# Start-up constants handshake split over two semaphores in a two-layer graph kernel (pre-LayerNorm, adjacency products, row-normalised aggregation)

A Trainium2 kernel in raw Bass, reviewed for correctness before it was run.

## The reference

~~~python
import numpy as np
import jax
import jax.numpy as jnp
def _softmax(x, axis=-1):
    return jax.nn.softmax(x, axis=axis)
def _gelu(x):
    return jax.nn.gelu(x, approximate=True)
def _silu(x):
    return jax.nn.silu(x)
def _sigmoid(x):
    return jax.nn.sigmoid(x)
def _layernorm(x, axis=-1, eps=1e-05):
    m = jnp.mean(x, axis=axis, keepdims=True)
    v = jnp.var(x, axis=axis, keepdims=True)
    return (x - m) / jnp.sqrt(v + eps)
def _scatter_add(tgt, idx, src, axis=0):
    return tgt.at[idx].add(src)
def _segment_sum(src, seg, n):
    return jax.ops.segment_sum(src, seg, n)
kernel_name = 'mk_adj_preln_d2_adj_r2_517814'
def setup_inputs(seed: int=0):
    np.random.seed(seed)
    _w = jnp.asarray
    def _rec_inputs():
        import jax
        import jax.numpy as jnp
        _gk = jax.random.key(seed)
        x = 0.0001732 + 1 * jax.random.normal(jax.random.fold_in(_gk, 1), (5120, 64), jnp.float32)
        _a = jax.random.bernoulli(jax.random.fold_in(_gk, 2), 0.0015625, (5120, 5120))
        _af = _a.astype(jnp.float32)
        _af = _af * jax.random.uniform(jax.random.fold_in(_gk, 3), (5120, 5120), jnp.float32, 0.05, 0.02)
        adj = _af
        return (x, adj)
    x, adj = _rec_inputs()
    def _L0_gnn_setup():
        import jax, jax.numpy as jnp
        import numpy as np
        N_USERS = 2048
        N_ITEMS = 3072
        EMB = 64
        LN_EPS = 1e-05
        key = jax.random.key(seed)
        ks = jax.random.split(key, 10)
        N = N_USERS + N_ITEMS
        ego = jax.random.normal(ks[0], (N, EMB), jnp.float32)
        adj = (jax.random.uniform(ks[1], (N, N), jnp.float32) < 0.01).astype(jnp.float32) * 0.02
        xav = float(np.sqrt(6.0 / (EMB + EMB)))
        W_u = jax.random.uniform(ks[2], (EMB, EMB), jnp.float32, -xav, xav)
        W_i = jax.random.uniform(ks[3], (EMB, EMB), jnp.float32, -xav, xav)
        diag_u = jax.random.uniform(ks[4], (N_USERS,), jnp.float32, 0.99, 1.01)
        diag_i = jax.random.uniform(ks[5], (N_ITEMS,), jnp.float32, 0.99, 1.01)
        par_u = jax.random.uniform(ks[6], (2,), jnp.float32, 0.0, 0.99)
        par_i = jax.random.uniform(ks[7], (2,), jnp.float32, 0.0, 0.99)
        ln_gamma = jnp.ones((EMB,), jnp.float32)
        ln_beta = jnp.zeros((EMB,), jnp.float32)
        return {'ego_embeddings': ego, 'adj': adj, 'W_u': W_u, 'diag_u': diag_u, 'par_u': par_u, 'W_i': W_i, 'diag_i': diag_i, 'par_i': par_i, 'ln_gamma': ln_gamma, 'ln_beta': ln_beta}
    _L0_gnn_all = _L0_gnn_setup()
    _L0_gnn_in = {k: v for k, v in _L0_gnn_all.items() if k in ('W_u', 'diag_u', 'par_u', 'W_i', 'diag_i', 'par_i', 'ln_gamma', 'ln_beta')}
    del _L0_gnn_all
    def _L1_gnn_setup():
        import jax, jax.numpy as jnp
        import numpy as np
        N = 8192
        F = 64
        O = 64
        key = jax.random.key(seed)
        k1, k2, k3 = jax.random.split(key, 3)
        features = jax.random.normal(k1, (N, F), dtype=jnp.float32)
        adj = jax.random.uniform(k2, (N, N), dtype=jnp.float32)
        W = jax.random.normal(k3, (O, 2 * F), dtype=jnp.float32)
        return {'features': features, 'adj': adj, 'W': W}
    _L1_gnn_all = _L1_gnn_setup()
    _L1_gnn_in = {k: v for k, v in _L1_gnn_all.items() if k in ('W',)}
    del _L1_gnn_all
    return {'x': x, 'adj': adj, 'L0_gnn_W_u': _L0_gnn_in['W_u'], 'L0_gnn_diag_u': _L0_gnn_in['diag_u'], 'L0_gnn_par_u': _L0_gnn_in['par_u'], 'L0_gnn_W_i': _L0_gnn_in['W_i'], 'L0_gnn_diag_i': _L0_gnn_in['diag_i'], 'L0_gnn_par_i': _L0_gnn_in['par_i'], 'L0_gnn_ln_gamma': _L0_gnn_in['ln_gamma'], 'L0_gnn_ln_beta': _L0_gnn_in['ln_beta'], 'L1_gnn_W': _L1_gnn_in['W']}
def reference(x, adj, L0_gnn_W_u, L0_gnn_diag_u, L0_gnn_par_u, L0_gnn_W_i, L0_gnn_diag_i, L0_gnn_par_i, L0_gnn_ln_gamma, L0_gnn_ln_beta, L1_gnn_W):
    import jax
    import jax.numpy as jnp
    def _L0_gnn_ref(ego_embeddings, adj, W_u, diag_u, par_u, W_i, diag_i, par_i, ln_gamma, ln_beta):
        import jax, jax.numpy as jnp
        import numpy as np
        N_USERS = 2048
        N_ITEMS = 3072
        EMB = 64
        LN_EPS = 1e-05
        nu = diag_u.shape[0]
        res = ego_embeddings
        ego_u = ego_embeddings[:nu]
        ego_i = ego_embeddings[nu:]
        u = par_u[0] * par_u[1] * (diag_u[:, None] * ego_u @ W_u) + ego_u
        i = par_i[0] * par_i[1] * (diag_i[:, None] * ego_i @ W_i) + ego_i
        e = jnp.concatenate([u, i], axis=0)
        h = adj @ (adj.T @ e)
        mu = jnp.mean(h, axis=-1, keepdims=True)
        var = jnp.var(h, axis=-1, keepdims=True)
        out = (h - mu) * jax.lax.rsqrt(var + LN_EPS) * ln_gamma + ln_beta + res
        return out
    def _L1_gnn_ref(features, adj, W):
        import jax, jax.numpy as jnp
        import numpy as np
        N = 8192
        F = 64
        O = 64
        deg = jnp.sum(adj, axis=1, keepdims=True)
        neigh = adj @ features / (deg + 1.0)
        data = jnp.concatenate([features, neigh], axis=-1)
        return data @ W.T
    h = jnp.maximum(_layernorm(x, axis=-1), 0.0)
    x = x + _L0_gnn_ref(h, adj, L0_gnn_W_u, L0_gnn_diag_u, L0_gnn_par_u, L0_gnn_W_i, L0_gnn_diag_i, L0_gnn_par_i, L0_gnn_ln_gamma, L0_gnn_ln_beta)
    h = jnp.maximum(_layernorm(x, axis=-1), 0.0)
    x = x + _L1_gnn_ref(h, adj, L1_gnn_W)
    return x
_drawn_inputs = setup_inputs
def setup_inputs(seed=0):
    import zlib
    import numpy as np
    out = dict(_drawn_inputs(seed))
    spreads = {'L0_gnn_ln_gamma': (1.0, 0.2), 'L0_gnn_ln_beta': (0.0, 0.1)}
    factors = {}
    for name, (base, spread) in spreads.items():
        noise = np.random.default_rng([zlib.crc32(name.encode()), seed]).standard_normal(out[name].shape)
        drawn = base * np.exp(spread * noise) if base else spread * noise
        out[name] = jnp.asarray(drawn.astype(out[name].dtype))
    for name, factor in factors.items():
        out[name] = (out[name] * factor).astype(out[name].dtype)
    return out
~~~

## The kernel before

This version failed with a semaphore race:

~~~text
SemaphoreRace: Activation (I-3750) waits for semaphore $112 consts >= 4, which can be met by Pool (I-1052) (incremented it to 1), DVE (I-4309) (incremented it to 2), Pool (I-1053) (incremented it to 3), DVE (I-4310) (incremented it to 4) and also by Pool (I-1052) (incremented it to 1), DVE (I-4309) (incremented it to 2), Pool (I-1053) (incremented it to 3), Pool (I-1055) (incremented it to 5): on hardware the wait may pass after either.
~~~

~~~python
from contextlib import ExitStack
import concourse.bass as bass
from concourse import mybir
F32 = mybir.dt.float32
BF16 = mybir.dt.bfloat16
ALU = mybir.AluOpType
ACT = mybir.ActivationFunctionType
AX = mybir.AxisListType
P = 128
N = 5120
D = 64
EPS = 1e-5
NT = N // P
W = 512
CB = W // P
NBLK = N // W
KR = CB
KN = NT - KR
QS = (N - W) // 4
LAST = N - W
BANK = 512
G = BANK // D
NG = NT // G
AG = 2
ASLOTS = 5
BG = 2
BSLOTS = 4
BT = 4
OG = 8
SMALL = 16
EARLY = 8
N_USERS = 2048
KU = (N_USERS - QS) // 32
ORDER = [NG - 1] + list(range(NG - 1))
assert NT % (AG * ASLOTS) == 0 and KN % BT == 0 and 4 * BT % (BG * BSLOTS) == 0 and KN * 32 == QS
def early_after(k):
    return (k - 8) // 4 if k >= 8 and k % 4 == 0 else None
def build(nc, x, adj, W_u, diag_u, par_u, W_i, diag_i, par_i, gamma, beta, W1, out):
    with ExitStack() as ctx:
        def sb(name, shape, dt=F32):
            return ctx.enter_context(nc.sbuf_tensor(name, shape, dt))
        def sem(name):
            return ctx.enter_context(nc.semaphore(name))
        kept = sb("kept", [P, NT, CB, P])
        xr = sb("xr", [P, NT, D])
        eg = sb("eg", [P, NT, D])
        anat = sb("anat", [P, ASLOTS * AG, W])
        bnat = sb("bnat", [P, BSLOTS * BG, QS])
        bT = sb("bT", [P, 2, KN, P])
        tsb = sb("tsb", [P, CB, D])
        ident = sb("ident", [P, P])
        zeros = sb("zeros", [P, BANK], BF16)
        degp = sb("degp", [P, NT, NBLK])
        deg = sb("deg", [P, NT])
        deg1 = sb("deg1", [P, NT])
        rdeg = sb("rdeg", [P, NT])
        dtab = sb("dtab", [NT, 2, P])
        coef = sb("coef", [P, 2, NT])
        par = sb("par", [P, 2, 2])
        parp = sb("parp", [P, 2])
        wui = sb("wui", [P, D])
        wst = sb("wst", [P, 4, P])
        wbd = sb("wbd", [P, 4, D])
        gam = sb("gam", [P, D])
        bet = sb("bet", [P, D])
        eps = sb("eps", [P, 1])
        fT = sb("fT", [P, G // 2, P])
        st = sb("st", [P, 2, G, 6])
        mv = sb("mv", [P, 4, G, 2])
        sd = sb("sd", [P, 4, G])
        rs = sb("rs", [P, 4, G])
        nm = sb("nm", [P, 2, G])
        h0 = bT[:, 0, 0:NT // 2, :].rearrange("p a (b d) -> p (a b) d", b=2)
        h2 = bT[:, 1, 0:G, :].rearrange("p g (s d) -> p g s d", s=2)
        hT = bT[:, 1, G:2 * G, :]
        ps = ctx.enter_context(nc.psum_tensor("ps", [P, 8 * BANK], F32))
        TBANK, TR = NG, NG + 1
        def bank(b, n=BANK):
            return ps[:, b * BANK:b * BANK + n]
        hacc = ps[:, 0:NG * BANK].rearrange("p (k d) -> p k d", d=D)
        tacc = bank(TBANK, CB * D).rearrange("p (c d) -> p c d", d=D)
        def nacc(k):
            at = (k % NG) * BANK + (k // NG) * D
            return ps[:, at:at + D] if isinstance(k, int) else ps[:, bass.ds(at, D)]
        x_landed = sem("x_landed")
        small_landed = sem("small_landed")
        a_landed = [sem(f"a_landed{s}") for s in range(ASLOTS)]
        b_landed = [sem(f"b_landed{s}") for s in range(BSLOTS)]
        out_stored = sem("out_stored")
        consts = sem("consts")
        tabs_T = sem("tabs_T")
        tabs = sem("tabs")
        vec = sem("vec")
        pool_own = sem("pool_own")
        h0_var = sem("h0_var")
        h0_sd = sem("h0_sd")
        h0_rs = sem("h0_rs")
        h0_ready = sem("h0_ready")
        h2_ready = sem("h2_ready")
        h2_T = sem("h2_T")
        hT_ready = sem("hT_ready")
        hw_done = sem("hw_done")
        e_ready = sem("e_ready")
        deg_summed = sem("deg_summed")
        t_done = sem("t_done")
        t_ready = sem("t_ready")
        a2_done = sem("a2_done")
        tile_T = sem("tile_T")
        tile_kept = sem("tile_kept")
        h_done = sem("h_done")
        h_copied = sem("h_copied")
        hn_var = sem("hn_var")
        hn_sd = sem("hn_sd")
        hn_ready = sem("hn_ready")
        x2_ready = sem("x2_ready")
        x2_var = sem("x2_var")
        x2_sd = sem("x2_sd")
        x2_rs = sem("x2_rs")
        f_ready = sem("f_ready")
        f_T = sem("f_T")
        fT_ready = sem("fT_ready")
        y_done = sem("y_done")
        y_added = sem("y_added")
        g_ready = sem("g_ready")
        unit_T = sem("unit_T")
        row_done = sem("row_done")
        row_final = sem("row_final")
        xrb_ready = sem("xrb_ready")
        block = ctx.enter_context(nc.Block())
        def a_landed_count(i, k):
            return (i * (NT // (AG * ASLOTS)) + k // (AG * ASLOTS) + 1) * 64
        @block.sync
        def _(sp):
            for q in range(4):
                sp.dma_start(xr[32 * q:32 * q + 32, 0:KN, :],
                             x[q * QS:(q + 1) * QS, :].rearrange("(k r) d -> r k d", r=32)).then_inc(x_landed, 16)
            sp.dma_start(xr[:, KN:NT, :], x[LAST:N, :].rearrange("(k p) d -> p k d", p=P)).then_inc(x_landed, 16)
            def load_a(i, k, c0):
                n = i * NT + k
                s, y = k // AG % ASLOTS, k % (AG * ASLOTS)
                if not (isinstance(i, int) and n < AG * ASLOTS):
                    freed = n - AG * ASLOTS + AG
                    sp.wait_ge(tile_T, freed)
                    sp.wait_ge(deg_summed, freed)
                for q in (0, 2, 1, 3):
                    if k < KN:
                        src = adj[q * QS + 32 * k:q * QS + 32 * (k + AG), c0].rearrange("(y r) c -> r y c", r=32)
                    else:
                        src = adj[LAST + (k - KN) * P:LAST + (k - KN + AG) * P, c0].rearrange(
                            "(y q r) c -> q r y c", q=4, r=32)[q]
                    sp.dma_start(anat[32 * q:32 * q + 32, y:y + AG, :], src).then_inc(a_landed[s], 16)
            def load_b(i, u, last=False):
                j, R = u // 4, u % 4
                s, y = u // BG % BSLOTS, u % (BG * BSLOTS)
                for q in (0, 2, 1, 3):
                    cols = slice(q * QS, (q + 1) * QS)
                    if last:
                        r0 = LAST + j * P + 32 * R
                        src = adj[r0:r0 + BG * 32, cols].rearrange("(R r) c -> r R c", r=32)
                    else:
                        src = adj[0:LAST, cols].rearrange("(R k r) c -> k r R c", R=4, r=32)[
                            bass.ds(i * BT + j, 1), :, R:R + BG, :].rearrange("k r R c -> (k r) R c")
                    sp.dma_start(bnat[32 * q:32 * q + 32, y:y + BG, :], src).then_inc(b_landed[s], 16)
            for k in range(0, NT, AG):
                load_a(0, k, slice(0, W))
            with sp.Fori(1, NBLK - 1) as i:
                for k in range(0, NT, AG):
                    load_a(i, k, bass.ds(i * W, W))
            for k in range(0, NT, AG):
                load_a(NBLK - 1, k, slice(LAST, N))
                u = early_after(k)
                if u is not None and u % BG == 0:
                    load_b(0, u)
            for u in range(EARLY, 4 * BT, BG):
                sp.wait_ge(unit_T, u - BSLOTS * BG + BG)
                load_b(0, u)
            with sp.Fori(1, KN // BT) as i:
                for u in range(0, 4 * BT, BG):
                    sp.wait_ge(unit_T, i * (4 * BT) + (u - BSLOTS * BG + BG))
                    load_b(i, u)
            for u in range(0, 4 * BT, BG):
                sp.wait_ge(unit_T, KN * 4 + u - BSLOTS * BG + BG)
                load_b(KN // BT, u, last=True)
        @block.gpsimd
        def _(pool):
            nc.gpsimd.memset(ident[:], 0.0).then_inc(pool_own, 1)
            nc.gpsimd.memset(zeros[:], 0.0).then_inc(consts, 1)
            nc.gpsimd.memset(eps[:], EPS).then_inc(consts, 1)
            pool.wait_ge(pool_own, 1)
            nc.gpsimd.affine_select(out=ident[:], in_=ident[:], compare_op=ALU.not_equal, fill=1.0, base=0,
                                    pattern=[[-1, P]], channel_multiplier=1).then_inc(consts, 1)
            own = 1
            pool.wait_ge(tabs, 2)
            pool.wait_ge(small_landed, 16 * SMALL)
            for g in range(NG):
                ks = slice(g * G, g * G + G)
                pool.wait_ge(h0_ready, g + 1)
                if g >= 1:
                    pool.wait_ge(h2_T, g)
                for s in range(2):
                    nc.gpsimd.tensor_tensor(h2[:, :, s, :], h0[:, ks, :],
                                            coef[:, s, ks].unsqueeze(2).to_broadcast([P, G, D]),
                                            ALU.mult).then_inc(h2_ready, 1)
            for g in range(NG):
                ks = slice(g * G, g * G + G)
                nc.gpsimd.tensor_tensor(xr[:, ks, :], xr[:, ks, :], h0[:, ks, :], ALU.add).then_inc(pool_own, 1)
                own += 1
                pool.wait_ge(pool_own, own)
                nc.gpsimd.tensor_tensor(xr[:, ks, :], xr[:, ks, :], bet[:].unsqueeze(1).to_broadcast([P, G, D]),
                                        ALU.add).then_inc(xrb_ready, 1)
            pool.wait_ge(xrb_ready, NG)
            for c, g in enumerate(ORDER):
                ks = slice(g * G, g * G + G)
                pool.wait_ge(hn_ready, c + 1)
                nc.gpsimd.tensor_tensor(eg[:, ks, :], eg[:, ks, :], gam[:].unsqueeze(1).to_broadcast([P, G, D]),
                                        ALU.mult).then_inc(pool_own, 1)
                own += 1
                pool.wait_ge(pool_own, own)
                nc.gpsimd.tensor_tensor(xr[:, ks, :], xr[:, ks, :], eg[:, ks, :], ALU.add).then_inc(x2_ready, 1)
        @block.tensor
        def _(pe):
            pe.wait_ge(consts, 5)
            pe.wait_ge(small_landed, 16 * SMALL)
            for s in range(2):
                nc.tensor.transpose(bank(0)[:, s * NT:(s + 1) * NT], dtab[:, s, :], ident[0:NT, 0:NT])
            for s in range(4):
                mm = nc.tensor.transpose(bank(1)[:, s * P:(s + 1) * P], wst[:, s, :], ident[:])
            mm.then_inc(tabs_T, 1)
            def e_group(g):
                pe.wait_ge(h2_ready, 2 * g + 2)
                if g == 0:
                    pe.wait_ge(tabs, 2)
                if g >= 1:
                    pe.wait_ge(hT_ready, 2 * g)
                for y in range(G):
                    mm = nc.tensor.transpose(ps[:, y * P:(y + 1) * P], h2[:, y, :, :], ident[:])
                mm.then_inc(h2_T, 1)
                pe.wait_ge(hT_ready, 2 * g + 2)
                if g >= 1:
                    pe.wait_ge(e_ready, g)
                for y in range(G):
                    mm = nc.tensor.matmul(bank(2)[:, y * D:(y + 1) * D], hT[:, y, :], wui[:], start=True, stop=True)
                mm.then_inc(hw_done, 1)
            def product_t(i, k):
                n = i * NT + k
                pe.wait_ge(a_landed[k // AG % ASLOTS], a_landed_count(i, k))
                if k == 0 and not (isinstance(i, int) and i == 0):
                    pe.wait_ge(t_ready, i)
                for c in range(CB):
                    mm = nc.tensor.matmul(tacc[:, c, :], anat[:, k % (AG * ASLOTS), c * P:(c + 1) * P], eg[:, k, :],
                                          start=(k == 0 and c == 0), stop=(k == NT - 1), skip_group_check=True)
                if k == NT - 1:
                    mm.then_inc(t_done, 1)
            def product_h(i, k):
                pe.wait_ge(tile_kept, i * NT + k + 1)
                if k == 0:
                    pe.wait_ge(t_ready, i + 1)
                for c in range(CB):
                    mm = nc.tensor.matmul(hacc[:, k, :], kept[:, k, c, :], tsb[:, c, :],
                                          start=False, stop=False, skip_group_check=True)
                return mm
            def transposes(i, k):
                n = i * NT + k
                if not (isinstance(i, int) and n < 2):
                    pe.wait_ge(tile_kept, n - 1)
                for c in range(CB):
                    mm = nc.tensor.transpose(bank(TR + k % 2)[:, c * P:(c + 1) * P],
                                             anat[:, k % (AG * ASLOTS), c * P:(c + 1) * P], ident[:])
                mm.then_inc(tile_T, 1)
            def block_steps(i):
                for k in range(NT - 2):
                    product_t(i, k)
                    product_h(i - 1, k)
                    transposes(i, k)
                product_t(i, NT - 2)
                product_t(i, NT - 1)
                product_h(i - 1, NT - 2)
                product_h(i - 1, NT - 1).then_inc(a2_done, 1)
                transposes(i, NT - 2)
                transposes(i, NT - 1)
            e_group(0)
            for k in range(NT):
                if k % G == 0:
                    pe.wait_ge(e_ready, k // G + 1)
                product_t(0, k)
                transposes(0, k)
                if k % G == 3 and k // G + 1 < NG:
                    e_group(k // G + 1)
            for b in range(NG):
                nc.tensor.matmul(bank(b), zeros[:, 0:P], zeros[:], start=True, stop=False, skip_group_check=True)
            with pe.Fori(1, NBLK - 1) as i:
                block_steps(i)
            block_steps(NBLK - 1)
            pe.wait_ge(t_ready, NBLK)
            for g in ORDER:
                for k in range(g * G, g * G + G):
                    mm = product_h(NBLK - 1, k)
                mm.then_inc(h_done, 1)
            def g_group(c):
                g = ORDER[c]
                pe.wait_ge(f_ready, c + 1)
                if c >= 1:
                    pe.wait_ge(fT_ready, c)
                for y in range(0, G, 2):
                    mm = nc.tensor.transpose(bank(TR)[:, y * D:y * D + P], eg[:, g * G + y:g * G + y + 2, :], ident[:])
                mm.then_inc(f_T, 1)
            def gw_group(c):
                pe.wait_ge(fT_ready, c + 1)
                if c >= 1:
                    pe.wait_ge(y_added, c)
                    pe.wait_ge(g_ready, c)
                for y in range(G):
                    nc.tensor.matmul(bank(TR + 1)[:, y * D:(y + 1) * D], fT[:, y // 2, :], wbd[:, y % 2, :],
                                     start=True, stop=True)
                for y in range(G):
                    mm = nc.tensor.matmul(bank(TBANK)[:, y * D:(y + 1) * D], fT[:, y // 2, :], wbd[:, 2 + y % 2, :],
                                          start=True, stop=True)
                mm.then_inc(y_done, 1)
            def kept_share(k):
                for c in range(CB):
                    nc.tensor.matmul(nacc(k), kept[:, k, c, :], eg[:, KN + c, :],
                                     start=(k < NG and c == 0), stop=False, skip_group_check=True)
            for c in range(NG):
                g_group(c)
                gw_group(c)
                if c == 0:
                    pe.wait_ge(h_copied, NG)
                    pe.wait_ge(g_ready, 1)
                if c >= 1:
                    for k in range((c - 1) * 10, c * 10):
                        kept_share(k)
            pe.wait_ge(g_ready, NG)
            with pe.Fori(0, NT // BT) as i:
                for j in range(BT):
                    k = i * BT + j
                    pe.wait_ge(unit_T, k * 4 + 4)
                    for kk in range(KN):
                        mm = nc.tensor.matmul(nacc(k), bT[:, j % 2, kk, :], eg[:, kk, :],
                                              start=False, stop=(kk == KN - 1), skip_group_check=True)
                    mm.then_inc(row_done, 1)
        @block.scalar
        def _(act):
            def small(dst, src):
                act.dma_start(dst, src).then_inc(small_landed, 16)
            act.wait_ge(consts, 4)
            small(dtab[0:KN, 0, 0:32], diag_u[0:QS].rearrange("(k r) -> k r", r=32))
            small(dtab[0:KU, 0, 32:64], diag_u[QS:N_USERS].rearrange("(k r) -> k r", r=32))
            small(dtab[KU:KN, 1, 32:64], diag_i[0:2 * QS - N_USERS].rearrange("(k r) -> k r", r=32))
            for q in (2, 3):
                small(dtab[0:KN, 1, 32 * q:32 * q + 32],
                      diag_i[q * QS - N_USERS:(q + 1) * QS - N_USERS].rearrange("(k r) -> k r", r=32))
            small(dtab[KN:NT, 1, :], diag_i[LAST - N_USERS:].rearrange("(k p) -> k p", p=P))
            small(par[:, 0, :], par_u.partition_broadcast(P))
            small(par[:, 1, :], par_i.partition_broadcast(P))
            small(wui[0:D, :], W_u)
            small(wui[D:P, :], W_i)
            for s in range(2):
                small(wst[0:D, 2 * s, 0:D], W1[:, s * D:(s + 1) * D])
                small(wst[0:D, 2 * s + 1, D:P], W1[:, s * D:(s + 1) * D])
            small(gam[:], gamma.partition_broadcast(P))
            small(bet[:], beta.partition_broadcast(P))
            def h0_std(g):
                act.wait_ge(h0_var, g + 1)
                nc.scalar.activation(sd[:, g % 2, :], mv[:, g % 2, :, 1], ACT.Sqrt, bias=eps[:]).then_inc(h0_sd, 1)
            def h0_relu(g):
                act.wait_ge(h0_rs, g + 1)
                for y in range(G):
                    a = nc.scalar.activation(h0[:, g * G + y, :], xr[:, g * G + y, :], ACT.Relu,
                                             bias=nm[:, g % 2, y:y + 1], scale=rs[:, g % 2, y:y + 1])
                a.then_inc(h0_ready, 1)
            def hT_copy(g):
                act.wait_ge(h2_T, g + 1)
                if g >= 1:
                    act.wait_ge(hw_done, g)
                for s in range(2):
                    nc.scalar.copy(hT[:, s * (G // 2):(s + 1) * (G // 2), :],
                                   bank(s).rearrange("p (y r) -> p y r", r=P)).then_inc(hT_ready, 1)
            def keep(i, k):
                act.wait_ge(tile_T, i * NT + k + 1)
                nc.scalar.copy(kept[:, k, :, :], bank(TR + k % 2).rearrange("p (c r) -> p c r", r=P)
                               ).then_inc(tile_kept, 1)
            def copy_t(i, first=False):
                act.wait_ge(t_done, i + 1)
                if not first:
                    act.wait_ge(a2_done, i)
                nc.scalar.copy(tsb[:], tacc).then_inc(t_ready, 1)
            act.wait_ge(consts, 5)
            h0_std(0)
            h0_relu(0)
            h0_std(1)
            hT_copy(0)
            h0_relu(1)
            for k in range(NT):
                keep(0, k)
                if k % G == 3:
                    g = k // G + 1
                    if g < NG:
                        hT_copy(g)
                    if g + 1 < NG:
                        h0_std(g + 1)
                        h0_relu(g + 1)
            copy_t(0, first=True)
            with act.Fori(1, NBLK - 1) as i:
                for k in range(NT - 2):
                    keep(i, k)
                copy_t(i)
                keep(i, NT - 2)
                keep(i, NT - 1)
            for k in range(NT - 2):
                keep(NBLK - 1, k)
            copy_t(NBLK - 1)
            keep(NBLK - 1, NT - 2)
            keep(NBLK - 1, NT - 1)
            for c, g in enumerate(ORDER):
                act.wait_ge(h_done, c + 1)
                nc.scalar.copy(eg[:, g * G:(g + 1) * G, :], hacc[:, g * G:(g + 1) * G, :]).then_inc(h_copied, 1)
            def std(c, which, have, give):
                act.wait_ge(have, c + 1)
                nc.scalar.activation(sd[:, which, :], mv[:, which, :, 1], ACT.Sqrt, bias=eps[:]).then_inc(give, 1)
            for s in range(NG + 4):
                if s < NG:
                    std(s, s % 2, hn_var, hn_sd)
                c = s - 2
                if 0 <= c < NG:
                    std(c, 2 + c % 2, x2_var, x2_sd)
                    act.wait_ge(x2_rs, c + 1)
                    g = ORDER[c]
                    for y in range(G):
                        a = nc.scalar.activation(eg[:, g * G + y, :], xr[:, g * G + y, :], ACT.Relu,
                                                 bias=nm[:, c % 2, y:y + 1], scale=rs[:, 2 + c % 2, y:y + 1])
                    a.then_inc(f_ready, 1)
                c = s - 2
                if 0 <= c < NG:
                    act.wait_ge(f_T, c + 1)
                    if c >= 1:
                        act.wait_ge(y_done, c)
                    nc.scalar.copy(fT[:], bank(TR).rearrange("p (y r) -> p y r", r=P)).then_inc(fT_ready, 1)
                c = s - 3
                if 0 <= c < NG:
                    g = ORDER[c]
                    act.wait_ge(y_done, c + 1)
                    nc.scalar.copy(eg[:, g * G:(g + 1) * G, :],
                                   bank(TBANK).rearrange("p (y d) -> p y d", d=D)).then_inc(g_ready, 1)
            for k in range(0, KN, OG):
                m = min(OG, KN - k)
                act.wait_ge(row_final, k + m)
                for q in range(4):
                    act.dma_start(out[q * QS + 32 * k:q * QS + 32 * (k + m), :].rearrange("(y r) d -> r y d", r=32),
                                  xr[32 * q:32 * q + 32, k:k + m, :]).then_inc(out_stored, 16)
            act.wait_ge(row_final, NT)
            act.dma_start(out[LAST:N, :].rearrange("(k p) d -> p k d", p=P), xr[:, KN:NT, :]).then_inc(out_stored, 16)
            act.wait_ge(out_stored, 16 * (4 * ((KN + OG - 1) // OG) + 1))
        @block.vector
        def _(dve):
            own = [0]
            def link(ins):
                own[0] += 1
                ins.then_inc(vec, 1)
                dve.wait_ge(vec, own[0])
            nc.vector.memset(dtab[:], 0.0).then_inc(consts, 1)
            nc.vector.memset(wst[:], 0.0).then_inc(consts, 1)
            dve.wait_ge(small_landed, 16 * SMALL)
            link(nc.vector.tensor_tensor(parp[:], par[:, :, 0], par[:, :, 1], ALU.mult))
            dve.wait_ge(tabs_T, 1)
            nc.vector.tensor_copy(wbd[:], bank(1).rearrange("p (s c) -> p s c", c=P)[:, :, 0:D]).then_inc(tabs, 1)
            nc.vector.tensor_tensor(coef[:], bank(0, 2 * NT).rearrange("p (s k) -> p s k", s=2),
                                    parp[:].unsqueeze(2).to_broadcast([P, 2, NT]), ALU.mult).then_inc(tabs, 1)
            def moments(src, which, give):
                for y in range(G):
                    ins = nc.vector.bn_stats(st[:, which % 2, y, :], src[:, y, :])
                link(ins)
                for y in range(G):
                    ins = nc.vector.bn_aggr(mv[:, which, y, :], st[:, which % 2, y, :])
                ins.then_inc(give, 1)
            def reciprocal(which, have, c):
                dve.wait_ge(have, c + 1)
                link(nc.vector.reciprocal(rs[:, which, :], sd[:, which, :]))
            def neg_mean(slot, which, give):
                nc.vector.scalar_tensor_tensor(out=nm[:, slot, :], in0=mv[:, which, :, 0], scalar=-1.0,
                                               in1=rs[:, which, :], op0=ALU.mult, op1=ALU.mult).then_inc(give, 1)
            def h0_moments(g):
                moments(xr[:, g * G:(g + 1) * G, :], g % 2, h0_var)
            def h0_scale(g):
                reciprocal(g % 2, h0_sd, g)
                if g >= 2:
                    dve.wait_ge(h0_ready, g - 1)
                neg_mean(g % 2, g % 2, h0_rs)
            def make_e(g):
                dve.wait_ge(hw_done, g + 1)
                dve.wait_ge(h0_ready, g + 1)
                nc.vector.tensor_tensor(eg[:, g * G:(g + 1) * G, :], bank(2).rearrange("p (y d) -> p y d", d=D),
                                        h0[:, g * G:(g + 1) * G, :], ALU.add).then_inc(e_ready, 1)
            def row_sum(i, k):
                dve.wait_ge(a_landed[k // AG % ASLOTS], a_landed_count(i, k))
                nc.vector.tensor_reduce(degp[:, k, bass.ds(i, 1)], anat[:, k % (AG * ASLOTS), :], AX.X, ALU.add
                                        ).then_inc(deg_summed, 1)
            dve.wait_ge(x_landed, 16 * 5)
            h0_moments(0)
            h0_moments(1)
            h0_scale(0)
            h0_scale(1)
            make_e(0)
            for k in range(NT):
                row_sum(0, k)
                g = k // G + 1
                if k % G == 0 and g + 1 < NG:
                    dve.wait_ge(h0_ready, g)
                    h0_moments(g + 1)
                if k % G == 1 and g + 1 < NG:
                    h0_scale(g + 1)
                if k % G == 3 and g < NG:
                    make_e(g)
            with dve.Fori(1, NBLK - 1) as i:
                for k in range(NT):
                    row_sum(i, k)
            def unit(k, R, j):
                u = 4 * j + R
                loads = (k - j) * 4 // (BG * BSLOTS) + u // (BG * BSLOTS) + 1
                dve.wait_ge(b_landed[u // BG % BSLOTS], loads * 64)
                nc.vector.transpose(bT[:, j % 2, :, 32 * R:32 * R + 32], bnat[:, u % (BG * BSLOTS), :]
                                    ).then_inc(unit_T, 1)
            for k in range(NT):
                row_sum(NBLK - 1, k)
                if early_after(k) is not None:
                    u = early_after(k)
                    if u == 0:
                        dve.wait_ge(xrb_ready, NG)
                    unit(u // 4, u % 4, u // 4)
            dve.wait_ge(deg_summed, NBLK * NT)
            link(nc.vector.tensor_reduce(deg[:], degp[:], AX.X, ALU.add))
            link(nc.vector.tensor_scalar(deg1[:], deg[:], 1.0, None, ALU.add))
            link(nc.vector.reciprocal(rdeg[:], deg1[:]))
            for s in range(NG + 4):
                if s < NG:
                    g = ORDER[s]
                    dve.wait_ge(h_copied, s + 1)
                    moments(eg[:, g * G:(g + 1) * G, :], s % 2, hn_var)
                c = s - 2
                if 0 <= c < NG:
                    g = ORDER[c]
                    dve.wait_ge(x2_ready, c + 1)
                    moments(xr[:, g * G:(g + 1) * G, :], 2 + c % 2, x2_var)
                if s < NG:
                    g = ORDER[s]
                    reciprocal(s % 2, hn_sd, s)
                    for y in range(G):
                        ins = nc.vector.tensor_scalar(eg[:, g * G + y, :], eg[:, g * G + y, :],
                                                      mv[:, s % 2, y, 0:1], rs[:, s % 2, y:y + 1],
                                                      ALU.subtract, ALU.mult)
                    ins.then_inc(hn_ready, 1)
                if 0 <= c < NG:
                    reciprocal(2 + c % 2, x2_sd, c)
                    if c >= 2:
                        dve.wait_ge(f_ready, c - 1)
                    neg_mean(c % 2, 2 + c % 2, x2_rs)
                c = s - 3
                if 0 <= c < NG:
                    g = ORDER[c]
                    dve.wait_ge(y_done, c + 1)
                    dve.wait_ge(f_ready, c + 1)
                    nc.vector.tensor_tensor(xr[:, g * G:(g + 1) * G, :],
                                            bank(TR + 1).rearrange("p (y d) -> p y d", d=D),
                                            xr[:, g * G:(g + 1) * G, :], ALU.add).then_inc(y_added, 1)
            def finish(k):
                row = xr[:, bass.ds(k, 1), :].rearrange("p k d -> p (k d)")
                nc.vector.scalar_tensor_tensor(out=row, in0=nacc(k), scalar=rdeg[:, bass.ds(k, 1)], in1=row,
                                               op0=ALU.mult, op1=ALU.add).then_inc(row_final, 1)
            dve.wait_ge(y_added, NG)
            def row_tile(k, j):
                dve.wait_ge(row_done, k - 1)
                unit(k, 0, j)
                finish(k - 2)
                for R in range(1, 4):
                    unit(k, R, j)
            for k in (2, 3):
                row_tile(k, k)
            with dve.Fori(1, NT // BT) as i:
                for j in range(BT):
                    row_tile(i * BT + j, j)
            for k in (NT - 2, NT - 1):
                dve.wait_ge(row_done, k + 1)
                finish(k)
_INS = ['x', 'adj', 'L0_gnn_W_u', 'L0_gnn_diag_u', 'L0_gnn_par_u', 'L0_gnn_W_i', 'L0_gnn_diag_i',
        'L0_gnn_par_i', 'L0_gnn_ln_gamma', 'L0_gnn_ln_beta', 'L1_gnn_W']
def kernel(**inputs):
    import numpy as _np
    import concourse.bacc as _bacc
    from concourse import mybir as _mybir
    from concourse.bass_utils import run_bass_kernel_spmd as _run
    nc = _bacc.Bacc("TRN2", target_bir_lowering=False, num_devices=1)
    arrays, args = {}, []
    for name in _INS:
        a = _np.ascontiguousarray(inputs[name])
        arrays[f"in_{name}"] = a
        args.append(nc.dram_tensor(f"in_{name}", a.shape, _mybir.dt.from_np(a.dtype), kind="ExternalInput").ap())
    args.append(nc.dram_tensor("out", (N, D), _mybir.dt.float32, kind="ExternalOutput").ap())
    build(nc, *args)
    r = _run(nc, [arrays], core_ids=[0])
    return r.results[0]["out"]
~~~

## The change

The kernel runs both graph layers in raw engine blocks. It streams the adjacency by column blocks for `adj @ (adj.T @ e)`, keeps the last block transposed on chip, and then streams the rest by row tiles for the second layer. The change separates the DVE memsets of `dtab` and `wst`, which now count on `zeroed`, from the three Pool constants counted on `consts`. The ScalarE DMA queue waits for exactly the two memsets, and the wait for the constants has a single producer engine.

~~~diff
--- before.py
+++ after.py
@@ -86,8 +86,9 @@
         small_landed = sem("small_landed")
         a_landed = [sem(f"a_landed{s}") for s in range(ASLOTS)]
         b_landed = [sem(f"b_landed{s}") for s in range(BSLOTS)]
         out_stored = sem("out_stored")
+        zeroed = sem("zeroed")
         consts = sem("consts")
         tabs_T = sem("tabs_T")
         tabs = sem("tabs")
         vec = sem("vec")
@@ -218,9 +219,9 @@
                 pool.wait_ge(pool_own, own)
                 nc.gpsimd.tensor_tensor(xr[:, ks, :], xr[:, ks, :], eg[:, ks, :], ALU.add).then_inc(x2_ready, 1)
         @block.tensor
         def _(pe):
-            pe.wait_ge(consts, 5)
+            pe.wait_ge(consts, 3)
             pe.wait_ge(small_landed, 16 * SMALL)
             for s in range(2):
                 nc.tensor.transpose(bank(0)[:, s * NT:(s + 1) * NT], dtab[:, s, :], ident[0:NT, 0:NT])
             for s in range(4):
@@ -341,9 +342,9 @@
         @block.scalar
         def _(act):
             def small(dst, src):
                 act.dma_start(dst, src).then_inc(small_landed, 16)
-            act.wait_ge(consts, 4)
+            act.wait_ge(zeroed, 2)
             small(dtab[0:KN, 0, 0:32], diag_u[0:QS].rearrange("(k r) -> k r", r=32))
             small(dtab[0:KU, 0, 32:64], diag_u[QS:N_USERS].rearrange("(k r) -> k r", r=32))
             small(dtab[KU:KN, 1, 32:64], diag_i[0:2 * QS - N_USERS].rearrange("(k r) -> k r", r=32))
             for q in (2, 3):
@@ -383,9 +384,9 @@
                 act.wait_ge(t_done, i + 1)
                 if not first:
                     act.wait_ge(a2_done, i)
                 nc.scalar.copy(tsb[:], tacc).then_inc(t_ready, 1)
-            act.wait_ge(consts, 5)
+            act.wait_ge(consts, 3)
             h0_std(0)
             h0_relu(0)
             h0_std(1)
             hT_copy(0)
@@ -456,10 +457,10 @@
             def link(ins):
                 own[0] += 1
                 ins.then_inc(vec, 1)
                 dve.wait_ge(vec, own[0])
-            nc.vector.memset(dtab[:], 0.0).then_inc(consts, 1)
-            nc.vector.memset(wst[:], 0.0).then_inc(consts, 1)
+            nc.vector.memset(dtab[:], 0.0).then_inc(zeroed, 1)
+            nc.vector.memset(wst[:], 0.0).then_inc(zeroed, 1)
             dve.wait_ge(small_landed, 16 * SMALL)
             link(nc.vector.tensor_tensor(parp[:], par[:, :, 0], par[:, :, 1], ALU.mult))
             dve.wait_ge(tabs_T, 1)
             nc.vector.tensor_copy(wbd[:], bank(1).rearrange("p (s c) -> p s c", c=P)[:, :, 0:D]).then_inc(tabs, 1)
~~~

## The check

The check is the build for the chip, then a run in the instruction-level simulator with its race detector on. The run must end, and the outputs must be finite and agree with the reference within bounds. The ways it can end:

A. it passes
B. a data race: two accesses to the same memory (SBUF, PSUM or DRAM) that nothing orders, a PSUM bank conflict among them
C. a semaphore race: a wait that different increments can meet, or an increment or clear that is not ordered with a wait and can change what the wait sees
D. deadlock or hang: instructions wait on each other for ever, whether the build finds the cycle, the simulator stops, or the run times out
E. NaN or inf turns up in an output or on the way
F. wrong values: finite, but they differ from the reference by more than the check allows
G. a read of memory that was never written or still holds another tile's data, or an access out of bounds
H. the build refuses the kernel: no space, an operand or instruction that the hardware rules do not allow, or a check of the builder such as low-precision accumulation
I. the chip stops the program with an error

## The review, before the run

**Changed semaphores.** `zeroed` receives two increments, both from DVE, and Act waits for 2. `consts` receives three, all from Pool (`zeros`, `eps`, the `affine_select`), and PE and Act wait for 3. Each wait needs every increment, so the old ambiguity is gone.

PE no longer waits on the DVE memsets directly. They are still ordered: memsets → `zeroed` → Act → the small DMAs → `small_landed`, which PE awaits at 256. The `small` calls number 6 + 2 + 2 + 4 + 2 = 16, matching `SMALL`.

**Checked and found safe**
- `a_landed`: each slot load is four DMAs, 64 counts. A reload waits for `tile_T` and `deg_summed` at n−8, so both old tiles are free.
- `kept`: `keep(i,k)` follows `transposes(i,k)`, which PE issues after `product_h(i-1,k)`.
- `tsb`/`tacc`: `copy_t(i)` waits for `t_done` i+1 and `a2_done` i. PE's `t_ready` waits protect bank 5.
- PSUM accumulation: only the first matmul into bank 5 per block has `start`. The zero matmuls set the bits of banks 0–4 after `e_ready` 5 and `hT_ready` 10. `kept_share` starts each bank once.
- `bT` over `h0`/`h2`/`hT`: DVE has waited for `xrb_ready` 5 and `hw_done` 5.
- `rs`, `nm`, `sd`, `mv` reuse: `x2_sd` for c comes after the Relu of c−2 in Act's order, and `nm` has its `f_ready` wait.
- `st[0]` is rewritten at s=2 right behind the `bn_aggr` that reads it. That is a same-engine write after read, which is low risk.
- Start-up chain h0 → h2 → hT → e: every wait can be met with ten tiles preloaded.
- SBUF use is about 209 KB per partition, under 208 KiB. The arithmetic and the node layout agree with the reference.

**Least trusted: the tail pipeline between PE and Act.** After group 0, PE runs:
```
if c == 0:
    pe.wait_ge(h_copied, NG)
    pe.wait_ge(g_ready, 1)
```
Only then does it reach `g_group(1)`, whose last transpose makes `f_T` equal 2.

Act's loop over `s` proceeds as follows.
- s=2: the Relu for c=0 gives `f_ready` 1. Act waits for `f_T` 1 and copies `fT`, giving `fT_ready` 1. There is no s−3 work yet.
- PE then runs `gw_group(0)`, giving `y_done` 1, and stops at `g_ready >= 1`.
- s=3: `std(3)`, then the x2 `std` and Relu for c=1, giving `f_ready` 2. Next comes `act.wait_ge(f_T, c + 1)` with c = 1, which needs 2.
- The copy that first increments `g_ready` is the third section of s=3 (c = s−3 = 0). It sits behind that wait in Act's program order.

So PE waits for `g_ready` 1, which Act gives only after `f_T` 2. Act waits for `f_T` 2, which PE gives only after `g_ready` 1. No other engine increments either semaphore.

The remaining engines then stall:
- DVE finishes s=3 and stops in s=4 at `hn_sd` 5, which Act's `std(4)` would give.
- Pool waits for `hn_ready` 5.
- SP passes u=14 with `unit_T` 8, then stops at 10.

Without that early wait the schedule would flow. `g_group(1)` could issue, and the `g_ready` 1 wait inside `gw_group(1)` comes after `f_T` 2. The wait needs to stand after `g_group(1)`, before the first `kept_share`, where `gw_group(1)` already has it.

This code is untouched by the diff. The earlier run reported a race from the start of the kernel, so it gives no evidence that the tail was ever executed. No unordered access was found before that point.

Chances: A 3%, B 4%, C 3%, D 86%, E 0.5%, F 1%, G 1%, H 1%, I 0.5%.

Forecast: D

## The result

The version failed with a data race.

~~~text
RaceCondition: Single-core race (core 0)
WRITE(st) without proper synchronization with prior op READ(st) which is DVE instruction #570, but this WRITE is only synchronized with DVE instructions through #569.
Prior Instruction I-5037 : DVE BNStatsAggregate wait:S[vec]>=19 out=[dt.float32@mv_set:[[64, 128], [1, 2]]] in=[dt.float32@st_set:[[96, 128], [1, 6]]] 
Current Instruction I-5046 : DVE BNStats wait:S[x2_ready]>=1 out=[dt.float32@st_set:[[96, 128], [1, 6]]] in=[dt.float32@xr_set+2048:[[2560, 128], [1, 64]]] 
~~~

## The repair

A later version passed the same check. Against the failing version:

~~~diff
--- before.py
+++ after.py
@@ -65,7 +65,7 @@
         bet = sb("bet", [P, D])
         eps = sb("eps", [P, 1])
         fT = sb("fT", [P, G // 2, P])
-        st = sb("st", [P, 2, G, 6])
+        st = sb("st", [P, 4, G, 6])
         mv = sb("mv", [P, 4, G, 2])
         sd = sb("sd", [P, 4, G])
         rs = sb("rs", [P, 4, G])
@@ -324,10 +324,9 @@
             for c in range(NG):
                 g_group(c)
                 gw_group(c)
-                if c == 0:
+                if c >= 1:
                     pe.wait_ge(h_copied, NG)
                     pe.wait_ge(g_ready, 1)
-                if c >= 1:
                     for k in range((c - 1) * 10, c * 10):
                         kept_share(k)
             pe.wait_ge(g_ready, NG)
@@ -468,10 +467,10 @@
                                     parp[:].unsqueeze(2).to_broadcast([P, 2, NT]), ALU.mult).then_inc(tabs, 1)
             def moments(src, which, give):
                 for y in range(G):
-                    ins = nc.vector.bn_stats(st[:, which % 2, y, :], src[:, y, :])
+                    ins = nc.vector.bn_stats(st[:, which, y, :], src[:, y, :])
                 link(ins)
                 for y in range(G):
-                    ins = nc.vector.bn_aggr(mv[:, which, y, :], st[:, which % 2, y, :])
+                    ins = nc.vector.bn_aggr(mv[:, which, y, :], st[:, which, y, :])
                 ins.then_inc(give, 1)
             def reciprocal(which, have, c):
                 dve.wait_ge(have, c + 1)
~~~

## Which parts matter

Each of these was run through the same check:

- only the part of the repair at lines 68 to 68 (from `st = sb("st", [P, 2, G, 6])`) of the failing version: failed with a data race, as before
- only the part of the repair at lines 327 to 330 (from `if c == 0:`) of the failing version: failed with a data race, as before
- only the part of the repair at lines 471 to 474 (from `ins = nc.vector.bn_stats(st[:, which % 2, y, :], src[:, y, :])`) of the failing version: was refused by the build ("IndexError: index 2 for dimension 1 is out of range [0, 2) for [128, 2, 8, 6]. Note bass does not support negative indexing. /   line 598, in kernel: build(nc, *args) /   line 454, in build: @block.vector")
- the repair without its part at lines 68 to 68 (from `st = sb("st", [P, 2, G, 6])`) of the failing version: was refused by the build ("IndexError: index 2 for dimension 1 is out of range [0, 2) for [128, 2, 8, 6]. Note bass does not support negative indexing. /   line 597, in kernel: build(nc, *args) /   line 453, in build: @block.vector")
- the repair without its part at lines 327 to 330 (from `if c == 0:`) of the failing version: deadlocked ("DeadlockException: Deadlock detected! / simulate(): machine quiescent with 17 timeline(s) still parked — deadlock: /   core 0 I-1112: parked on SemWait { wait: SyncWait { sync_type: semaphore, id: 137, ant_name: Some("hn_ready"), wait_mode: sem_ge_imm, wait_value: Some(5), wait_reg: None }, receive_overhead_ns: 35 }")
- the repair without its part at lines 471 to 474 (from `ins = nc.vector.bn_stats(st[:, which % 2, y, :], src[:, y, :])`) of the failing version: failed with a data race, as before

## Why

**The fault.** `moments` picks its statistics slot with `which % 2`, and `st` has two slots. In the tail loop the layer-0 LayerNorm uses `which = s % 2`, and the second LayerNorm uses `which = 2 + c % 2` with `c = s - 2`. The parities of `s` and `c` agree, so in every trip with both calls (s = 2, 3, 4) they land on the same slot.

At s = 2 the DVE program runs in this order:

1. `moments(eg[...], 0, hn_var)` issues eight `bn_stats` into `st[:, 0]`. `link` then waits on `vec` for the last of them.
2. Eight `bn_aggr` read `st[:, 0]`. Only the last one increments anything, and it increments `hn_var`.
3. `dve.wait_ge(x2_ready, c + 1)` with c = 0.
4. `moments(xr[...], 2, x2_var)` starts with a `bn_stats` into `st[:, 0, 0, :]`.

Nothing DVE waits on between 2 and 4 covers the `bn_aggr` instructions. `x2_ready` 1 descends from `hn_ready` 1, which belongs to trip s = 0. The wait that would cover them is `hn_sd` inside `reciprocal(s % 2, hn_sd, s)`, because ScalarE gives it only after `hn_var`. It stands after the second `moments`.

**The message fits by count.** Links before this point are 1 for `parp`, 10 for the five h0 groups (one in `moments`, one in `reciprocal`), 3 for the degree, and 2 each for s = 0 and s = 1. That makes 18, so the link in s = 2 is the 19th: `wait:S[vec]>=19`. The write reads `xr_set+2048`, and `ORDER[0]` is 4, so its first row is 32 and 32 × 64 = 2048. DVE is synchronised through #569, the instruction just before the first `bn_aggr`, #570. That fits the last linked `bn_stats`.

**What cures it.** The repair needs `st = sb("st", [P, 4, G, 6])` together with `st[:, which, y, :]` in both loops. The larger buffer alone still raced, since the index was still taken modulo 2. The index alone was refused as out of range. Together they remove the sharing rather than silence the check. The two LayerNorms no longer meet in a slot, and each reuse two trips later follows a `reciprocal` whose `have` wait reaches the old `bn_aggr`.

**What the PE lines do.** They have no part in the race: alone, they left it as before. They cure a second fault behind it, since the repair without them deadlocked, with Pool parked on `hn_ready` at 5.

In the failing version PE reaches `pe.wait_ge(g_ready, 1)` after `gw_group(0)`, before `g_group(1)` can raise `f_T` to 2. ScalarE in trip s = 3 waits for `f_T` 2 before the later section that first increments `g_ready`. Each holds what the other needs. DVE and Pool stall behind them.

The repair puts the wait after `g_group(1)`. That message prints only the Pool wait, so the PE–ScalarE cycle itself is read from the code.

**The diff under review.** It touches neither place. The semaphore race it addressed is not reported again, and this run got as far as the tail loop.

## On a chip

Harm from the race on a chip looks unlikely but is not measured here. Each `bn_aggr` and the `bn_stats` that overwrites its six values are eight instructions apart, and the Trainium skill's "PSUM — Partial Sum Buffer" page calls the VectorE queue strict FIFO. The stale results measured on the page "VectorE: DVE Perf Modes" are same-engine reads after writes, not this write after read; the deadlock behind it would stop a chip as well, by the code's own waits.

## The review in hindsight

The review found the exact place and set it aside: "`st[0]` is rewritten at s=2 right behind the `bn_aggr` that reads it. That is a same-engine write after read, which is low risk." It named no wait that covers the read, and the race detector did not accept program order on DVE here. Its later sentence, "No unordered access was found before that point", passes over this line.

The code gave reason to doubt. `link` exists to make DVE wait for its own instructions, and Pool does the same with `pool_own`. Every reuse of a `st` slot other than by the second `moments` call of trips s = 2, 3 and 4 follows a `reciprocal` whose wait reaches the old `bn_aggr`; those three come before it. With the check including a race detector, that deserved a search for a covering wait.

Order also mattered: the overwrite is in trip s = 2, while the predicted deadlock needs ScalarE in trip s = 3, so the race comes first.

The deadlock analysis itself was right. The repair without its PE lines deadlocked with Pool parked on `hn_ready` at 5, as the review had said, and the review's proposed move of the wait matches the repair. It was the second fault, not the first.

## What to carry to other kernels

When a buffer slot is chosen by a modulus, list every caller in one trip and see which pairs fall on the same slot. For each reuse, same-engine write after read included, name the wait that covers the last reader; in the run above, the race detector did not accept program order on DVE. When several faults are found, place them in execution order, because the run above reported only the earlier one. A fix for an early failure can expose faults in untouched code that no earlier run had reported.
